# Placement of the row-maximum score products across the steps of the first attention unit

A Trainium2 kernel in raw Bass, reviewed for correctness before it was run.

## The reference

~~~python
import numpy as np
import jax
import jax.numpy as jnp
def _softmax(x, axis=-1):
    return jax.nn.softmax(x, axis=axis)
def _gelu(x):
    return jax.nn.gelu(x, approximate=True)
def _silu(x):
    return jax.nn.silu(x)
def _sigmoid(x):
    return jax.nn.sigmoid(x)
def _layernorm(x, axis=-1, eps=1e-05):
    m = jnp.mean(x, axis=axis, keepdims=True)
    v = jnp.var(x, axis=axis, keepdims=True)
    return (x - m) / jnp.sqrt(v + eps)
def _scatter_add(tgt, idx, src, axis=0):
    return tgt.at[idx].add(src)
def _segment_sum(src, seg, n):
    return jax.ops.segment_sum(src, seg, n)
kernel_name = 'mk_prb_d1_jaxref_r8_5b882e'
def setup_inputs(seed: int=0):
    np.random.seed(seed)
    _w = jnp.asarray
    def _L0_attn_setup():
        import jax, jax.numpy as jnp
        import numpy as np
        EMBED_DIM = 128
        NUM_HEADS = 16
        HEAD_DIM = EMBED_DIM // NUM_HEADS
        WL_CHANNELS = 16
        BATCH = 1
        SEQ = 128
        KERR = 2.7e-18 * 1000000.0
        SCALE = 1.0 / np.sqrt(HEAD_DIM)
        W_INIT = 0.02
        key = jax.random.key(seed)
        ks = jax.random.split(key, 7)
        x = jax.random.normal(ks[0], (BATCH, SEQ, EMBED_DIM), dtype=jnp.float32)
        Wq = jax.random.normal(ks[1], (EMBED_DIM, EMBED_DIM), dtype=jnp.float32) * W_INIT
        Wk = jax.random.normal(ks[2], (EMBED_DIM, EMBED_DIM), dtype=jnp.float32) * W_INIT
        Wv = jax.random.normal(ks[3], (EMBED_DIM, EMBED_DIM), dtype=jnp.float32) * W_INIT
        Wo = jax.random.normal(ks[4], (EMBED_DIM, EMBED_DIM), dtype=jnp.float32) * W_INIT
        bq = jnp.zeros((EMBED_DIM,), jnp.float32)
        bk = jnp.zeros((EMBED_DIM,), jnp.float32)
        bv = jnp.zeros((EMBED_DIM,), jnp.float32)
        bo = jnp.zeros((EMBED_DIM,), jnp.float32)
        phase_modulators = jax.random.normal(ks[5], (WL_CHANNELS, NUM_HEADS), dtype=jnp.float32)
        interference_weights = jnp.ones((WL_CHANNELS,), jnp.float32)
        return {'x': x, 'Wq': Wq, 'bq': bq, 'Wk': Wk, 'bk': bk, 'Wv': Wv, 'bv': bv, 'Wo': Wo, 'bo': bo, 'phase_modulators': phase_modulators, 'interference_weights': interference_weights}
    _L0_attn_in = _L0_attn_setup()
    def _L0_ffn_setup():
        import jax, jax.numpy as jnp
        import numpy as np
        B, S, D = (4, 256, 128)
        E = 8
        DFF = 512
        CAP_FACTOR = 1.25
        key = jax.random.key(seed)
        ks = jax.random.split(key, 4)
        std_gate = float(np.sqrt(0.1 / D))
        inputs = jax.random.normal(ks[0], (B, S, D), dtype=jnp.float32)
        gate_w = jax.random.normal(ks[1], (E, D), dtype=jnp.float32) * std_gate
        w1 = jax.random.normal(ks[2], (E, D, DFF), dtype=jnp.float32) * (1.0 / np.sqrt(D))
        b1 = jnp.zeros((E, DFF), dtype=jnp.float32)
        w2 = jax.random.normal(ks[3], (E, DFF, D), dtype=jnp.float32) * (1.0 / np.sqrt(DFF))
        b2 = jnp.zeros((E, D), dtype=jnp.float32)
        return {'inputs': inputs, 'gate_w': gate_w, 'w1': w1, 'b1': b1, 'w2': w2, 'b2': b2}
    _L0_ffn_in = _L0_ffn_setup()
    _d = {'L0_attn_x': _L0_attn_in['x'], 'L0_attn_Wq': _L0_attn_in['Wq'], 'L0_attn_bq': _L0_attn_in['bq'], 'L0_attn_Wk': _L0_attn_in['Wk'], 'L0_attn_bk': _L0_attn_in['bk'], 'L0_attn_Wv': _L0_attn_in['Wv'], 'L0_attn_bv': _L0_attn_in['bv'], 'L0_attn_Wo': _L0_attn_in['Wo'], 'L0_attn_bo': _L0_attn_in['bo'], 'L0_attn_phase_modulators': _L0_attn_in['phase_modulators'], 'L0_attn_interference_weights': _L0_attn_in['interference_weights'], 'L0_ffn_gate_w': _L0_ffn_in['gate_w'], 'L0_ffn_w1': _L0_ffn_in['w1'], 'L0_ffn_b1': _L0_ffn_in['b1'], 'L0_ffn_w2': _L0_ffn_in['w2'], 'L0_ffn_b2': _L0_ffn_in['b2']}
    _x0 = _d['L0_attn_x']
    _d['L0_attn_x'] = jax.random.normal(jax.random.fold_in(jax.random.key(seed), 1), (16, 256, 128), dtype=_x0.dtype)
    del _x0
    return _d
def reference(L0_attn_x, L0_attn_Wq, L0_attn_bq, L0_attn_Wk, L0_attn_bk, L0_attn_Wv, L0_attn_bv, L0_attn_Wo, L0_attn_bo, L0_attn_phase_modulators, L0_attn_interference_weights, L0_ffn_gate_w, L0_ffn_w1, L0_ffn_b1, L0_ffn_w2, L0_ffn_b2):
    def _L0_attn_ref(x, Wq, bq, Wk, bk, Wv, bv, Wo, bo, phase_modulators, interference_weights):
        import jax, jax.numpy as jnp
        import numpy as np
        EMBED_DIM = 128
        NUM_HEADS = 16
        HEAD_DIM = EMBED_DIM // NUM_HEADS
        WL_CHANNELS = 16
        BATCH = 1
        SEQ = 128
        KERR = 2.7e-18 * 1000000.0
        SCALE = 1.0 / np.sqrt(HEAD_DIM)
        W_INIT = 0.02
        B, S, E = x.shape
        H, D = (NUM_HEADS, HEAD_DIM)
        def proj(W, b):
            y = jnp.einsum('bse,ef->bsf', x, W) + b
            return y.reshape(B, S, H, D).transpose(0, 2, 1, 3)
        Q = proj(Wq, bq)
        K = proj(Wk, bk)
        V = proj(Wv, bv)
        cos_pm = jnp.cos(phase_modulators)
        def wl_step(acc, wl):
            cpm, iw = wl
            m = cpm[None, :, None, None]
            Qw = Q * m
            Kw = K * m
            scores = jnp.einsum('bhqd,bhkd->bhqk', Qw, Kw) * SCALE
            scores = scores * jnp.cos(KERR * scores * scores)
            attn = jax.nn.softmax(scores, axis=-1)
            out = jnp.einsum('bhqk,bhkd->bhqd', attn, V)
            return (acc + out * iw, None)
        acc0 = jnp.zeros((B, H, S, D), x.dtype)
        acc, _ = jax.lax.scan(wl_step, acc0, (cos_pm, interference_weights))
        combined = acc / WL_CHANNELS
        combined = combined.transpose(0, 2, 1, 3).reshape(B, S, E)
        return jnp.einsum('bse,ef->bsf', combined, Wo) + bo
    def _L0_ffn_ref(inputs, gate_w, w1, b1, w2, b2):
        import jax, jax.numpy as jnp
        import numpy as np
        B, S, D = (4, 256, 128)
        E = 8
        DFF = 512
        CAP_FACTOR = 1.25
        d_model = inputs.shape[-1]
        tokens = inputs.reshape(-1, d_model)
        T = tokens.shape[0]
        num_experts = gate_w.shape[0]
        capacity = int(np.ceil(CAP_FACTOR * T / num_experts))
        logits = jnp.einsum('td,ed->te', tokens.astype(jnp.float32), gate_w)
        probs = jax.nn.softmax(logits, axis=-1)
        expert_idx = jnp.argmax(probs, axis=-1)
        mask = jax.nn.one_hot(expert_idx, num_experts, dtype=jnp.float32)
        ranks = jnp.cumsum(mask, axis=0) - 1.0
        keep = (ranks < capacity) * mask
        pos = ranks.astype(jnp.int32)
        sec_mask = jax.nn.one_hot(pos, capacity, dtype=jnp.float32) * keep[:, :, None]
        combine_weights = probs[:, :, None] * sec_mask
        dispatch = jnp.einsum('tec,td->ecd', sec_mask, tokens)
        h = jax.nn.relu(jnp.einsum('ecd,edh->ech', dispatch, w1) + b1[:, None, :])
        expert_out = jnp.einsum('ech,ehd->ecd', h, w2) + b2[:, None, :]
        ans = jnp.einsum('tec,ecd->td', combine_weights, expert_out)
        return ans.reshape(inputs.shape)
    x = L0_attn_x
    xn = _layernorm(x, axis=-1)
    x = x + _L0_attn_ref(xn, L0_attn_Wq, L0_attn_bq, L0_attn_Wk, L0_attn_bk, L0_attn_Wv, L0_attn_bv, L0_attn_Wo, L0_attn_bo, L0_attn_phase_modulators, L0_attn_interference_weights) + _L0_ffn_ref(xn, L0_ffn_gate_w, L0_ffn_w1, L0_ffn_b1, L0_ffn_w2, L0_ffn_b2)
    return x
_drawn_inputs = setup_inputs
def setup_inputs(seed=0):
    import zlib
    import numpy as np
    out = dict(_drawn_inputs(seed))
    spreads = {'L0_attn_bq': (0.0, 0.8),
     'L0_attn_bk': (0.0, 0.8),
     'L0_attn_bv': (0.0, 0.379),
     'L0_attn_bo': (0.0, 0.1),
     'L0_attn_interference_weights': (1.0, 0.6),
     'L0_ffn_b1': (0.0, 0.585),
     'L0_ffn_b2': (0.0, 0.416)}
    factors = {'L0_attn_Wq': 8.0,
     'L0_attn_Wk': 8.0,
     'L0_attn_Wv': 8.0,
     'L0_attn_Wo': 2.913,
     'L0_attn_phase_modulators': 8.0}
    for name, (base, spread) in spreads.items():
        noise = np.random.default_rng([zlib.crc32(name.encode()), seed]).standard_normal(out[name].shape)
        drawn = base * np.exp(spread * noise) if base else spread * noise
        out[name] = jnp.asarray(drawn.astype(out[name].dtype))
    for name, factor in factors.items():
        out[name] = (out[name] * factor).astype(out[name].dtype)
    return out
~~~

## The kernel before

This version passed the check below.

Parts that the change does not touch are left out, as marked.

~~~python
import numpy as np
import concourse.bass as bass
from concourse import mybir
from contextlib import ExitStack
def attention_and_experts(nc, x, Wq, bq, Wk, bk, Wv, bv, Wo, bo, phase, weights, gate_w, w1, b1, w2, b2, out):
    f32, bf16, i32 = mybir.dt.float32, mybir.dt.bfloat16, mybir.dt.int32
    ALU, ACT, AX = mybir.AluOpType, mybir.ActivationFunctionType, mybir.AxisListType
    ds = bass.ds
    BATCH, SEQ, D = x.shape
    W, H = phase.shape
    HD = D // H
    E, _, DFF = w1.shape
    P = 128
    TOK = BATCH * SEQ
    TILES = TOK // P
    QT = SEQ // P
    SIDES = 2
    SIDE_B = BATCH // SIDES
    SIDE_TILES = TILES // SIDES
    SIDE_TOK = TOK // SIDES
    UNITS = SIDES * H
    BLK = QT * SEQ
    COLS = SIDE_B * BLK
    BANK = 512
    CAP = -(-5 * TOK // (4 * E))
    CT = CAP // P
    HC = CAP // 2
    FCH = DFF // P
    SCALE = 1.0 / np.sqrt(HD)
    KERR = 2.7e-18 * 1000000.0
    EPS = 1e-5
    PARTS = 3
    PROD = PARTS * PARTS * HD
    MAXROW = 96
    STACK = MAXROW + PARTS
    VC = 32
    OC = HD + 1
    SLOTS = VC // OC
    LEAD = (SLOTS - 1) * OC
    GR = 4
    OTW = (BANK // P) * GR
    TWO_PI = 2.0 * np.pi
# ... lines 43 to 45 left out
    ROUND = 1.5 * 2.0**23
    S_PLAIN = 0.9 * np.sqrt(2.0**-12 / KERR)
    parts_dram = nc.dram_tensor("qk_parts", (2, SIDES, D, PARTS, SIDE_TOK), bf16, kind="Internal").ap()
    slots_dram = nc.dram_tensor("dispatched", (E * CAP + TOK, D), f32, kind="Internal").ap()
    expert_dram = nc.dram_tensor("expert_out", (E * CAP, D), f32, kind="Internal").ap()
    TB = BANK // P
    NQ = TOK // BANK
    NQ_SIDE = NQ // SIDES
    CHUNKS = 4
    CH = TILES // CHUNKS
    WH = W // 2
    RING = 2
    FIRST_OF = (0, 3, 6, 8, 11, 14)
    LAST_OF = (2, 5, 7, 10, 13, 15)
    GROUPS = len(FIRST_OF)
    GROUP_OF = tuple(sum(w > last for last in LAST_OF) for w in range(W))
    DCOLS = 4 * SEQ
    ALL_CHUNKS = COLS // DCOLS
    DOPS = 7
    MANT = 2.0**23
    LOG2E = float(np.log2(np.e))
    FLOOR = -127.0 * MANT
    QUAD = (-2.20121121, 14.14633, 2.04406053, 2.66350)
    LN_FACTOR = float(np.log(2.0 * 73.88484))
    ZCOLS = 1024
    PIECES = ((W - 1, 0, 2), (W - 1, 1, 2), (W - 2, 0, 1))
    POPS = 6
    LIFT = 10
    V_DOWN = 2.0**-100
    ROOTS = (-0.07851280705355106, 12.30441024849494, 37.67976180032056)
    MANT_PART = 24.020003830677574
    LN_PIECE = float(np.log(2.0**(129 - LIFT) * V_DOWN * 73.88706912195197))
    ctx = ExitStack()
    with ctx:
        def sb(name, shape, dt=f32):
            return ctx.enter_context(nc.sbuf_tensor(name, shape, dt))
        def sem(name):
            return ctx.enter_context(nc.semaphore(name))
# ... lines 84 to 106 left out
        T = [sb(f"T{i}", [P, COLS]) for i in range(2)]
        Pr = [sb(f"Pr{i}", [P, COLS]) for i in range(RING)]
        work = sb("work", [P, 2 * CAP + 4 * DFF])
        PARTW = PARTS * BANK // 2
# ... lines 111 to 147 left out
        banks = [ctx.enter_context(nc.psum_tensor(f"bank{i}", [P, BANK], f32)) for i in range(7)]
        bank_b = ctx.enter_context(nc.psum_tensor("bank_b", [P, 2 * BANK], bf16))
# ... lines 150 to 153 left out
        LOADS = (1 + PARTS) * 16
        parts_out = [sem(f"parts_out{i}") for i in range(2)]
        small_in, const_ready = sem("small_in"), sem("const_ready")
        SMALL = 5 * 16
# ... lines 158 to 180 left out
        K_HALF = SIDE_TOK
        Q0, K0 = T[1][:, 0:K_HALF], T[1][:, K_HALF:2 * K_HALF]
        HALF_B = SIDE_B // 2
        HALF_T = SIDE_TILES // 2
        RG = P // HALF_B
# ... lines 186 to 224 left out
        GB = PART0 + 2 * NQ_SIDE
# ... lines 226 to 586 left out
        SEED = float(0x5F3759DF)
        att = ExitStack()
        with att:
            def asem(name):
                return att.enter_context(nc.semaphore(name))
            rows_in = [asem(f"rows_in{i}") for i in range(2)]
            ROWS = PARTS * 16
# ... lines 594 to 613 left out
            LOGITS = SIDE1 + NQ_SIDE
            C0 = LOGITS + 1
            QKV0 = C0 + 2
            EI = 2 + 2 * FCH + CT
            X0 = QKV0 + 3 * NQ_SIDE
            XO = X0 + E * EI
# ... lines 620 to 744 left out
                n = [ROUTED[w]]
                def link(ins):
                    n[0] += 1
                    ins.then_inc(route, 1)
                    dve.wait_ge(route, n[0])
                if w == 0:
                    dve.wait_ge(x_made, C0)
                    nc.vector.tensor_copy(logits[:, SIDE_TILES * E:], x_bank[LOGITS % 2][:, 0:SIDE_TILES * E]).then_inc(x_read, 1)
                if w == 4:
                    dve.wait_ge(x_read, C0)
                    dve.wait_ge(pool_const, 15)
                    for i in range(2):
                        dve.wait_ge(part_out[i], 32)
                    raw = logits[:, :].rearrange("p (t e) -> p t e", e=E)
                    link(nc.vector.reduce_max(r[:, 0, :], raw, AX.X))
                    nc.vector.tensor_tensor(g[0], raw, over(r[:, 0, :], E), ALU.subtract).then_inc(gate_in, 1)
                    dve.wait_ge(gate_in, 1)
                    link(nc.vector.scalar_tensor_tensor(g[2], g[0], 0.0, order8[:, :].unsqueeze(1).to_broadcast(te), ALU.is_ge, ALU.mult))
                if w == 5:
                    link(nc.vector.reduce_max(r[:, 1, :], g[2], AX.X))
                    link(nc.vector.tensor_tensor(g[3], g[2], over(r[:, 1, :], E), ALU.is_equal))
                    nc.vector.tensor_copy(maskb[:, :], lg[:, 3, :]).then_inc(mask_ready, 1)
                if w == 6:
                    dve.wait_ge(x_made, C0 + 2)
                    dve.wait_ge(gate_exp, 1)
                    link(nc.vector.tensor_copy(lg[:, 2, :], x_bank[0][:, 0:TILES * E]))
                    link(nc.vector.memset(lg[:, 0, 0:E], 0.0))
                    nc.vector.tensor_copy(lg[:, 0, E:TILES * E], x_bank[1][:, 0:(TILES - 1) * E]).then_inc(x_read, 2)
                    dve.wait_ge(x_read, C0 + 2)
                if 7 <= w < 12:
                    shift = 1 << (w - 7)
                    a, b = (0, 4) if w % 2 else (4, 0)
                    link(nc.vector.tensor_copy(lg[:, b, 0:shift * E], lg[:, a, 0:shift * E]))
                    link(nc.vector.tensor_tensor(lg[:, b, shift * E:], lg[:, a, shift * E:], lg[:, a, 0:(TILES - shift) * E], ALU.add))
                if w == 12:
                    link(nc.vector.tensor_tensor(g[5], g[2], g[4], ALU.add))
                    link(nc.vector.tensor_tensor(g[2], g[5], g[3], ALU.mult))
                    link(nc.vector.reduce_sum(r[:, 4, :], g[2], AX.X))
                if w == 13:
                    link(nc.vector.tensor_tensor(g[5], g[3], ebase[:, :].unsqueeze(1).to_broadcast(te), ALU.mult))
                    link(nc.vector.reduce_sum(r[:, 5, :], g[5], AX.X))
                    link(nc.vector.reduce_sum(r[:, 2, :], g[1], AX.X))
                    link(nc.vector.reciprocal(r[:, 3, :], r[:, 2, :]))
                if w == 14:
                    link(nc.vector.tensor_scalar(r[:, 6, :], r[:, 4, :], float(CAP), None, ALU.is_lt))
                    link(nc.vector.tensor_tensor(r[:, 7, :], r[:, 4, :], r[:, 5, :], ALU.add))
                    link(nc.vector.tensor_tensor(r[:, 8, :], r[:, 7, :], token_row[:, :], ALU.subtract))
                    link(nc.vector.tensor_tensor(r[:, 9, :], r[:, 8, :], r[:, 6, :], ALU.mult))
                    link(nc.vector.tensor_tensor(r[:, 8, :], r[:, 9, :], token_row[:, :], ALU.add))
                if w == 15:
                    nc.vector.tensor_copy(idx_scatter[:, :], r[:, 8, :]).then_inc(index_ready, 1)
                    link(nc.vector.tensor_tensor(r[:, 9, :], r[:, 7, :], r[:, 6, :], ALU.mult))
                    nc.vector.tensor_copy(idx_gather[:, :], r[:, 9, :]).then_inc(index_ready, 1)
                    nc.vector.tensor_tensor(r[:, 0, :], r[:, 3, :], r[:, 6, :], ALU.mult).then_inc(index_ready, 1)
            links = {4: 2, 5: 2, 6: 2, 7: 2, 8: 2, 9: 2, 10: 2, 11: 2, 12: 3, 13: 4, 14: 5, 15: 1}
            ROUTED = [sum(links.get(v, 0) for v in range(w)) for w in range(W)]
            def act_gate(act):
                act.wait_ge(gate_in, 1)
                nc.scalar.activation(lg[:, 1, :], lg[:, 0, :], ACT.Exp).then_inc(gate_exp, 1)
            HALF_CH = CH // 2
            def pool_scatter(pool, c, after=None):
                if c == 0:
                    pool.wait_ge(index_ready, 3)
                    pool.wait_ge(zeroed, 16 * (E * CAP * D // (P * ZCOLS)))
                for t in range(c * HALF_CH, (c + 1) * HALF_CH):
                    if after is not None:
                        pool.wait_ge(exp_done, after + 2 * (t % HALF_CH))
                    pool.indirect_dma_start(out=slots_dram, out_offset=bass.IndirectOffsetOnAxis(
                        ap=idx_scatter[:, t:t + 1], axis=0), in_=xn[:, t, :], in_offset=None).then_inc(scattered, 16)
            def sp_expert_in(sp, e, par):
                sp.dma_start(e_x[par], slots_dram[ds(e * CAP, CAP), :].rearrange("(t p) d -> p t d", p=P)).then_inc(fc_in[par], 16)
                w1_rows = w1.rearrange("e d f -> (e d) f")
                w2_rows = w2.rearrange("e f d -> (e f) d")
                sp.dma_start(e_w1[par], w1_rows[ds(e * D, D), :]).then_inc(fc_in[par], 16)
                sp.dma_start(e_w2[par], w2_rows[ds(e * DFF, DFF), :].rearrange("(f p) d -> p f d", p=P)).then_inc(fc_in[par], 16)
                sp.dma_start(e_b2[par][:, :], b2.rearrange("e d -> (e d)")[ds(e * D, D)].partition_broadcast(P)).then_inc(fc_in[par], 16)
            def sp_expert_out(sp, e):
                sp.wait_ge(x_read, (e + 1) * EI + X0)
                sp.dma_start(expert_dram[ds(e * CAP, CAP), :].rearrange("(t p) d -> p t d", p=P), e_o).then_inc(fc_out, 16)
            def pe_expert(pe, e, pair_e, par, w):
                if w >= EI:
                    return
                bank = x_bank[w % 2]
                if w == 0:
                    pe.wait_ge(fc_in[par], (pair_e + 1) * 64)
                pe.wait_ge(x_read, e * EI + (X0 + w - 1 if w else X0))
                if w < 2:
                    for t in range(w * TB, min(CT, (w + 1) * TB)):
                        ins = nc.tensor.transpose(bank[:, (t % TB) * P:(t % TB + 1) * P], e_x[par][:, t, :], ident[:, :])
                elif w < 2 + 2 * FCH:
                    f, half = (w - 2) // 2, (w - 2) % 2
                    if w == 2:
                        pe.wait_ge(x_read, e * EI + (X0 + 2))
                    ins = nc.tensor.matmul(bank[:, 0:HC], e_w1[par][:, f * P:(f + 1) * P], e_xT[:, half * HC:(half + 1) * HC],
                                           start=True, stop=True)
                else:
                    t = w - 2 - 2 * FCH
                    if t == 0:
                        pe.wait_ge(x_read, e * EI + (X0 + 2 + 2 * FCH))
                    for f in range(FCH):
                        ins = nc.tensor.matmul(bank[:, 0:D], e_h[:, f, t * P:(t + 1) * P], e_w2[par][:, f, :], start=f == 0, stop=f == FCH - 1)
                ins.then_inc(x_made, 1)
            def dve_expert(dve, e, par, w):
                if w >= EI:
                    return
                bank = x_bank[w % 2]
                dve.wait_ge(x_made, e * EI + (X0 + w + 1))
                if w < 2:
                    t0, t1 = w * TB, min(CT, (w + 1) * TB)
                    ins = nc.vector.tensor_copy(e_xT[:, t0 * P:t1 * P], bank[:, 0:(t1 - t0) * P])
                elif w < 2 + 2 * FCH:
                    f, half = (w - 2) // 2, (w - 2) % 2
                    ins = nc.vector.tensor_scalar(e_h[:, f, half * HC:(half + 1) * HC], bank[:, 0:HC],
                                                  b1_s[:, :, :].rearrange("p e f -> p (e f)")[:, ds(e * FCH + f, 1)], 0.0, ALU.add, ALU.max)
                else:
                    t = w - 2 - 2 * FCH
                    if t == 0:
                        dve.wait_ge(fc_out, e * 16 + 16)
                    ins = nc.vector.tensor_tensor(e_o[:, t, :], bank[:, 0:D], e_b2[par][:, :], ALU.add)
                ins.then_inc(x_read, 1)
            got = region[:, :].rearrange("p (t d) -> p t d", d=D)
            def pool_gather(pool, c, after=None):
                if c == 0:
                    pool.wait_ge(fc_out, 16 * (E + 1))
                for t in range(c * HALF_CH, (c + 1) * HALF_CH):
                    if after is not None:
                        pool.wait_ge(exp_done, after + 2 * (t % HALF_CH))
                    pool.indirect_dma_start(out=got[:, t, :], out_offset=None, in_=expert_dram,
                                            in_offset=bass.IndirectOffsetOnAxis(ap=idx_gather[:, t:t + 1], axis=0)
                                            ).then_inc(gathered[c // 2], 16)
            def pool_combine(pool, c):
                s = slice(c * CH, (c + 1) * CH)
                pool.wait_ge(biased, TILES)
                pool.wait_ge(gathered[c], 16 * CH)
                nc.gpsimd.tensor_tensor(got[:, s, :], got[:, s, :], over(r[:, 0, s], D), ALU.mult).then_inc(pool_comb, 1)
                pool.wait_ge(pool_comb, c + 1)
                nc.gpsimd.tensor_tensor(base[:, s, :], base[:, s, :], got[:, s, :], ALU.add).then_inc(base_ready, 1)
            hv = heads[:, :].rearrange("p (t f) -> p t f", f=D)
            hT0 = region[:, 0:BANK]
            last_T = region[:, BANK:BANK + P]
            OUT_STEPS = W // 2
            OUT_ROWS = D - HD
            OUT_AT = {(UNITS - 2, 1 + 4 * n + 2 * k): (n, 2 * k) for n in range(NQ_SIDE) for k in range(2)}
            OUT_AT.update({(UNITS - 1, 5 + 2 * n + k): (NQ_SIDE + n, 2 * k) for n in range(NQ_SIDE) for k in range(2)})
            spread_rows = T[0][:, 0:SIDE_TILES * D]
            def pe_output(pe, n, w):
                i = XO + 2 * n
                if w == 0:
                    pe.wait_ge(x_read, i)
                    if n == NQ_SIDE:
                        pe.wait_ge(summed, UNITS - 1)
                    for q in range(TB):
                        ins = nc.tensor.transpose(x_bank[0][:, q * P:(q + 1) * P], hv[:, n * TB + q, :], ident[:, :])
                    ins.then_inc(x_made, 1)
                if w == 2:
                    pe.wait_ge(x_read, i + 1)
                    for q in range(TB):
                        k = slice(0, D if n < NQ_SIDE else OUT_ROWS)
                        ins = nc.tensor.matmul(x_bank[1][:, q * D:(q + 1) * D], hT0[k, q * P:(q + 1) * P], wo_s[k, :], start=True, stop=True)
                    ins.then_inc(x_made, 1)
            def dve_output(dve, n, w):
                i = XO + 2 * n
                if w == 0:
                    dve.wait_ge(x_made, i + 1)
                    dve.wait_ge(base_ready, CHUNKS)
                    nc.vector.tensor_copy(hT0, x_bank[0][:, :]).then_inc(x_read, 1)
                if w == 2:
                    dve.wait_ge(x_made, i + 2)
                    b = base[:, n * TB:(n + 1) * TB, :]
                    nc.vector.tensor_tensor(b, b, x_bank[1][:, :].rearrange("p (t d) -> p t d", d=D), ALU.add).then_inc(x_read, 1)
            ov = out.rearrange("b (t p) d -> p (b t) d", p=P)
            def sp_output(sp):
                for n in range(NQ_SIDE):
                    sp.wait_ge(x_read, XO + 2 * n + 2)
                    sp.dma_start(ov[:, n * TB:(n + 1) * TB, :], base[:, n * TB:(n + 1) * TB, :]).then_inc(stored0, 16)
                sp.wait_ge(stored0, 16 * NQ_SIDE)
            def load_rows(sp, u, par):
                sp.wait_ge(nm_copied, u + 2)
                for i in range(PARTS):
                    sp.dma_start(Qs[par][MAXROW + i:MAXROW + i + 1, :].rearrange("a (t c) -> a t c", c=P),
                                 nm_rows[i * SIDE_TILES:(i + 1) * SIDE_TILES, :]).then_inc(rows_in[par], 16)
            def numbers(u):
                return (0, 2 * SIDE_B)[u] if u < 2 else SIDE_B * (2 * u + 1)
            def scores_at(u, w):
                if u == 0:
                    return [(1, 0, p) for p in {6: (0, 1), 7: (2, 3), 9: (4, 5), 10: (6, 7)}.get(w, ())]
                windows = ((2, 0, 2 * SIDE_B), (3, 12, 4 * SIDE_B)) if u == 1 else ((u + 2, 0, numbers(u)),)
                return [(v, no, (w - w0) * 2 + c) for v, w0, no in windows for c in range(2) if v < UNITS and 0 <= w - w0 < SIDE_B // 2]
            def turns_at(u, w):
                if u == 0:
                    return [(1, SIDE_B, p) for p in {12: (0, 1), 13: (2, 3, 4), 14: (5, 6, 7)}.get(w, ())]
                if u == 1:
                    return [(2, 3 * SIDE_B, (w - 8) * 2 + c) for c in range(2) if 8 <= w < 8 + SIDE_B // 2]
                if u == UNITS - 1 or not 4 <= w < 4 + SIDE_B:
                    return []
                return [(u + 1, numbers(u) + (SIDE_B if u + 2 < UNITS else 0), w - 4)]
            SPLIT_AFTER = {(0, 10): (1, 0), (1, 3): (2, 2 * SIDE_B), (1, 15): (3, 4 * SIDE_B)}
            def split_after(u, w):
                if u < 2:
                    return SPLIT_AFTER.get((u, w))
                return (u + 2, numbers(u)) if w == 3 and u + 2 < UNITS else None
            def wait_stack(pe, v, p):
                if v == 1 and p < SIDE_B // 2:
                    pe.wait_ge(half_in, LOADS)
                else:
                    pe.wait_ge(stack_in[v % 2], LOADS * ((v + 1) // 2))
            def pe_scores(pe, no, par, p, rr):
                pe.wait_ge(sc_read, no + p + 1)
                for qt in range(QT):
                    ins = nc.tensor.matmul(sc_bank[rr][:, qt * SEQ:(qt + 1) * SEQ], Qs[par][0:PROD, ds(p * SEQ + qt * P, P)],
                                           Ks[par][0:PROD, ds(p * SEQ, SEQ)], start=True, stop=True)
                ins.then_inc(sc_made, 1)
            def dve_scores(dve, no, par, p, rr):
                dve.wait_ge(sc_made, no + p + 1)
                nc.vector.reduce_max(negmax[par][:, ds(p * QT, QT)], sc_bank[rr][:, :].rearrange("p (t k) -> p t k", k=SEQ),
                                     AX.X, negate=True).then_inc(sc_read, 1)
            def pe_transposed(pe, no, par, p, rr):
                pe.wait_ge(sc_read, no + p + 1)
                transposed_products(par, p, rr)
            def transposed_products(par, p, rr):
                for kt in range(QT):
                    ins = nc.tensor.matmul(sc_bank[rr][:, kt * SEQ:(kt + 1) * SEQ], Ks[par][0:STACK, ds(p * SEQ + kt * P, P)],
                                           Qs[par][0:STACK, ds(p * SEQ, SEQ)], start=True, stop=True)
                ins.then_inc(sc_made, 1)
            def dve_transposed(dve, no, par, p, rr):
                dve.wait_ge(sc_made, no + p + 1)
                nc.vector.tensor_copy(T[par][:, ds(p * BANK, BANK)], sc_bank[rr][:, :]).then_inc(sc_read, 1)
            def dve_split(dve, no, u, par):
                n = SIDE_TILES
                dve.wait_ge(sc_read, no + SIDE_B + 2)
                dve.wait_ge(nm_turned, u + 1)
                nc.vector.tensor_copy(nm_parts[:, 0:n], negmax[par][:, :]).then_inc(split, 1)
                dve.wait_ge(split, 4 * u + 1)
                nc.vector.tensor_tensor(nm_rest[:, :], negmax[par][:, :], nm_parts[:, 0:n], ALU.subtract).then_inc(split, 1)
                dve.wait_ge(split, 4 * u + 2)
                nc.vector.tensor_copy(nm_parts[:, n:2 * n], nm_rest[:, :]).then_inc(split, 1)
                dve.wait_ge(split, 4 * u + 3)
                nc.vector.tensor_tensor(nm_parts[:, 2 * n:3 * n], nm_rest[:, :], nm_parts[:, n:2 * n], ALU.subtract).then_inc(split, 1)
            def pe_turn_max(pe, u, into, heads_before=0):
                if heads_before:
                    pe.wait_ge(summed, heads_before)
                pe.wait_ge(split, 4 * u + 4)
                pe.wait_ge(nm_copied, u + 1)
                nc.tensor.transpose(into[:, 0:P], nm_parts[:, :], identb[:, :]).then_inc(nm_turned, 1)
            def dve_turn_max(dve, u, source):
                if u > 1:
                    dve.wait_ge(rows_in[1 - u % 2], ROWS * (u // 2))
                dve.wait_ge(nm_turned, u + 2)
                nc.vector.tensor_copy(nm_rows[:, :], source[0:PARTS * SIDE_TILES, 0:P]).then_inc(nm_copied, 1)
            LAST_EXP = (UNITS - 1, W - 2)
            def pe_products(pe, u, par, w):
                q = GROUP_OF[w]
                slot, bank = w - FIRST_OF[q], pv_bank[q % 2]
                shares = w == W - 1 and D_CHUNKS[u] > 0
                by_vector = D_CHUNKS[u] if shares else 0
                before_last = by_vector == ALL_CHUNKS and u == UNITS - 1
                opens = w == FIRST_OF[q] if u < UNITS - 1 or w < W - 2 else before_last
                closes = w == LAST_OF[q] if u < UNITS - 1 or w < W - 2 else not before_last
                pe.wait_ge(v_staged, u + 1)
                if not shares and (u, w) != LAST_EXP:
                    pe.wait_ge(exp_done, EXPS_BEFORE[u] + w + 1)
                if opens:
                    pe.wait_ge(pv_copied, u * GROUPS + q + 1)
                for half in range(2):
                    if (u, w) == LAST_EXP:
                        pe.wait_ge(*((last_half, 1), (exp_done, EXPS_BEFORE[u] + w + 1))[half])
                    for kt in range(QT):
                        c = half * QT + kt
                        if shares and c < by_vector:
                            pe.wait_ge(d_step, D_OPS_BEFORE[u] + DOPS * (c + 1))
                        if shares and c == by_vector:
                            pe.wait_ge(exp_done, EXPS_BEFORE[u] + w + 1)
                        for j in range(GR):
                            blk = (2 * j + half) * QT + kt
                            at = LEAD + blk * VC - slot * OC
                            if shares:
                                moving = shared[:, c, j * SEQ:(j + 1) * SEQ]
                            elif (u, w) == THIRD:
                                moving = third[:, blk * SEQ:(blk + 1) * SEQ]
                            else:
                                moving = Pr[long_no(u, w) % RING][:, blk * SEQ:(blk + 1) * SEQ]
                            ins = nc.tensor.matmul(bank[VC * j:VC * (j + 1), half * SEQ:(half + 1) * SEQ], Vst[par][:, at:at + VC],
                                                   moving, start=opens and half == 0 and kt == 0,
                                                   stop=closes and half == 1 and kt == QT - 1)
                ins.then_inc(whole_done if by_vector == ALL_CHUNKS else pv_done, 1)
            wide_y = shared[:, 0:2, :].rearrange("p c k -> p (c k)")
            wide_z = shared[:, 2:4, :].rearrange("p c k -> p (c k)")
            wide_m = d_both[:, :]
            def wide_product(pe, bank, w, half, kt, V, moving, opens=False, closes=False):
                for j in range(GR):
                    blk = (2 * j + half) * QT + kt
                    at = LEAD + blk * VC - (w - FIRST_OF[GROUPS - 1]) * OC
                    ins = nc.tensor.matmul(bank[VC * j:VC * (j + 1), half * SEQ:(half + 1) * SEQ], V[:, at:at + VC], moving(j, blk),
                                           start=opens, stop=closes)
                return ins
            def pe_pass(pe, u, i, final):
                w, half, tiles = PIECES[i]
                bank = x_bank[u % 2]
                if (i, final) == (0, 0):
                    pe.wait_ge(wide_staged, 2 * (WIDE_BEFORE[u] + 1))
                    pe.wait_ge(pv_copied, (u - 1) * GROUPS + 2)
                    pe.wait_ge(x_read, X0 if u < EU else XO)
                pe.wait_ge(d_step, D_OPS_BEFORE[u] + POPS * i + (POPS if final else 1))
                source, V = ((wide_y, V_mant), (wide_z, V_one))[final]
                last = final and i == len(PIECES) - 1
                for kt in range(tiles):
                    ins = wide_product(pe, bank, w, half, kt, V, lambda j, blk: source[:, (j * tiles + kt) * SEQ:(j * tiles + kt + 1) * SEQ],
                                       opens=(i, final, kt) == (0, 0, 0), closes=bool(last and kt == tiles - 1))
                ins.then_inc(whole_done if last else pass_done, 1)
            def pe_rest(pe, u):
                w = W - 2
                pe.wait_ge(exp_done, EXPS_BEFORE[u] + w + 1)
                for c in range(PIECES[-1][2], 2 * QT):
                    half, kt = divmod(c, QT)
                    ins = wide_product(pe, x_bank[u % 2], w, half, kt, Vst[u % 2],
                                       lambda j, blk: Pr[long_no(u, w) % RING][:, blk * SEQ:(blk + 1) * SEQ])
                ins.then_inc(pv_done, 1)
            def dve_wide(dve, u, n):
                i, op = divmod(n, POPS)
                made = D_OPS_BEFORE[u] + POPS * i
                passes = 5 * WIDE_BEFORE[u]
                w, half, tiles = PIECES[i]
                cols = GR * tiles * SEQ
                y, z, m = wide_y[:, 0:cols], wide_z[:, 0:cols], wide_m[:, 0:cols]
                r_, s_, q_ = ROOTS
                if op == 0:
                    if i == 0:
                        dve.wait_ge(sc_read, scores_read(u))
                        if KINDS[u - 1] == WIDE:
                            dve.wait_ge(pass_done, passes)
                        else:
                            shared_free(dve, u)
                    else:
                        dve.wait_ge(pass_done, passes + 2 * i - 1)
                    src = T[u % 2][:, :].rearrange("p (j r) -> p j r", j=GR)[:, :, half * QT * SEQ:(half * QT + tiles) * SEQ]
                    scale = cd[:, u:u + 1] if w == W - 1 else cd_before[:, u:u + 1]
                    ins = nc.vector.tensor_scalar(y.bitcast(i32).rearrange("p (j r) -> p j r", j=GR), src, scale, -LIFT * MANT, ALU.mult, ALU.add)
                elif op == 1:
                    dve.wait_ge(d_step, made + 1)
                    ins = nc.vector.tensor_scalar(m.bitcast(i32), y.bitcast(i32), 0x007FFFFF, 0x3F800000, ALU.bitwise_and, ALU.bitwise_or)
                elif op == 2:
                    dve.wait_ge(d_step, made + 2)
                    ins = nc.vector.scalar_tensor_tensor(m, m, r_, m, ALU.add, ALU.mult)
                elif op == 3:
                    dve.wait_ge(d_step, made + 3)
                    ins = nc.vector.scalar_tensor_tensor(m, m, s_, m, ALU.add, ALU.mult)
                elif op == 4:
                    if i:
                        dve.wait_ge(pass_done, passes + 2 * i)
                    elif KINDS[u - 1] == WIDE:
                        dve.wait_ge(whole_done, WHOLE_BEFORE[u])
                    ins = nc.vector.tensor_scalar(z.bitcast(i32), y.bitcast(i32), 0x7F800000, None, ALU.bitwise_and)
                else:
                    dve.wait_ge(d_step, made + 5)
                    ins = nc.vector.scalar_tensor_tensor(z, m, q_, z, ALU.add, ALU.mult)
                ins.then_inc(d_step, 1)
            def all_products_done(eng, u):
                eng.wait_ge(pv_done, 2 + EXPS_BEFORE[u + 1])
                if D_CHUNKS[u] == ALL_CHUNKS:
                    eng.wait_ge(whole_done, WHOLE_BEFORE[u] + 1)
            def shared_free(eng, u):
                sharing = [v for v in range(u) if D_CHUNKS[v]]
                if sharing:
                    all_products_done(eng, sharing[-1])
                else:
                    eng.wait_ge(pv_done, 2 + THIRD[1] + 1)
            def dve_d_exp(dve, u, par, i):
                c, op = divmod(i, DOPS)
                made = D_OPS_BEFORE[u] + DOPS * c
                r1, s1, r2, s2 = QUAD
                half, kt = divmod(c, QT)
# ... lines 1116 to 1190 left out
            THIRD = (0, 2)
# ... lines 1192 to 1251 left out
            COPY_AT = {3: 0, 6: 1, 8: 2, 11: 3, 14: 4, 17: 5}
            TURN_AT = {4: 0, 7: 1, 9: 2, 12: 3, 15: 4, 18: 5}
            SUM_AT = {7: 0, 9: 1, 11: 2, 14: 3, 17: 4, 19: 5}
            HEADS_AT = 4
            MAX_AT = 5
            def groups_at(table, u, w):
                return [(v, table[at]) for v, at in ((u - 1, w + W), (u, w)) if v >= 0 and at in table]
            LAST = UNITS // 2 - 1
            EPAIR = 5
            EU = 2 * EPAIR
            FIRST, NORM, SIDE, ROUTE, QKV, PLAIN, EXPERT, FINAL, WIDE = range(9)
            KINDS = ([FIRST, NORM, SIDE, ROUTE, QKV, QKV] + [WIDE] * (EU - 7) + [PLAIN] + [EXPERT] * E
                     + [WIDE] * (UNITS - 3 - EU - E) + [PLAIN] + [FINAL] * 2)
            D_CHUNKS = [{FIRST: 0, NORM: 3, SIDE: 3, ROUTE: 3, QKV: 3, PLAIN: 4, EXPERT: 4, FINAL: 4, WIDE: 4}[k] for k in KINDS]
            def before(counts):
                return [sum(counts[:u]) for u in range(UNITS + 1)]
            EXPS_BEFORE = before([W - (c == ALL_CHUNKS) for c in D_CHUNKS])
            LONG_BEFORE = before([W - (c > 0) - (u == 0) for u, c in enumerate(D_CHUNKS)])
            D_OPS_BEFORE = before([POPS * len(PIECES) if k == WIDE else DOPS * c for k, c in zip(KINDS, D_CHUNKS)])
            WIDE_BEFORE = before([k == WIDE for k in KINDS])
            WHOLE_BEFORE = before([c == ALL_CHUNKS for c in D_CHUNKS])
            LONG = [EXPS_BEFORE[u] + w for u in range(UNITS) for w in range(W - (D_CHUNKS[u] > 0)) if (u, w) != THIRD]
            D_OPS_AT = {0: (0,) * W,
# ... lines 1275 to 1277 left out
            WIDE_OPS_AT = (1, 1, 0, 1, 0, 2, 1, 2, 1, 1, 1, 2, 3, 2, 0, 0)
            PASS_AT = {3: ((0, 0),), 8: ((0, 1),), 9: ((1, 0),), 12: ((1, 1),), 13: ((2, 0),)}
            D_OPS_LAST = (2, 2, 2, 2, 2, 3, 2, 2, 2, 2, 2, 2, 2, 1, 0, 0)
            def scores_read(u):
                return {1: 2 * SIDE_B, 2: 4 * SIDE_B, UNITS - 1: numbers(UNITS - 2) + SIDE_B}.get(u, numbers(u)) + 2
            def max_of(u):
                return 2 if u == 1 else u + 2
# ... lines 1285 to 1290 left out
            PARTS_AT = {0: (0,), 1: (1,), 2: (2,), 3: (3,), 4: (4, 5), 5: (6, 7)}
            def plain_tensor(pe):
# ... lines 1293 to 1298 left out
                def step(u, w, par, kind):
# ... lines 1300 to 1311 left out
                    if kind == WIDE:
                        for i, final in PASS_AT.get(w, ()):
                            pe_pass(pe, u, i, final)
                    if (u, w) in LOGITS0_AT:
# ... lines 1316 to 1322 left out
                    if kind == FIRST:
                        for m in PARTS_AT.get(w, ()):
                            pe_part(pe, m)
                        if w == 8:
# ... lines 1327 to 1369 left out
            def plain_vector(dve):
# ... lines 1371 to 1375 left out
                def step(u, w, par, kind):
# ... lines 1377 to 1382 left out
                    if kind == FIRST:
                        for m in PARTS_AT.get(w, ()):
                            dve_part(dve, m)
                    for v, q in groups_at(COPY_AT, u, w):
# ... lines 1387 to 1450 left out
            def plain_gpsimd(pool):
# ... lines 1452 to 1473 left out
                CU = EU + E + 1
# ... lines 1475 to 1562 left out
            CHAIN = 13
# ... lines 1564 to 1797 left out
_INS = ['L0_attn_x', 'L0_attn_Wq', 'L0_attn_bq', 'L0_attn_Wk', 'L0_attn_bk', 'L0_attn_Wv', 'L0_attn_bv', 'L0_attn_Wo',
        'L0_attn_bo', 'L0_attn_phase_modulators', 'L0_attn_interference_weights', 'L0_ffn_gate_w', 'L0_ffn_w1',
        'L0_ffn_b1', 'L0_ffn_w2', 'L0_ffn_b2']
def kernel(**inputs):
# ... lines 1802 to 1807 left out
    for name in _INS:
        a = _np.ascontiguousarray(inputs[name])
        arrays[f"in_{name}_dram"] = a
        args.append(nc.dram_tensor(f"in_{name}_dram", a.shape, _mybir.dt.from_np(a.dtype), kind="ExternalInput").ap())
    shape = inputs['L0_attn_x'].shape
    out = nc.dram_tensor("out_0_dram", shape, _mybir.dt.float32, kind="ExternalOutput").ap()
# ... lines 1814 to 1817 left out
~~~

## The change

The kernel interleaves a later unit's query-key scores with the current unit's softmax steps, so that TensorE and VectorE have the row maxima ready before the transposed products need them. The change moves the eight score products of unit 1 inside unit 0 from steps 6, 7, 9 and 10 to steps 8, 9, 10 and 11. That leaves the early steps to the remaining projection and part work, and packs the scores into one contiguous run just before the transposed products at steps 12 to 14.

~~~diff
--- before.py
+++ after.py
@@ -926,9 +926,9 @@
             def numbers(u):
                 return (0, 2 * SIDE_B)[u] if u < 2 else SIDE_B * (2 * u + 1)
             def scores_at(u, w):
                 if u == 0:
-                    return [(1, 0, p) for p in {6: (0, 1), 7: (2, 3), 9: (4, 5), 10: (6, 7)}.get(w, ())]
+                    return [(1, 0, p) for p in {8: (0, 1), 9: (2, 3), 10: (4, 5), 11: (6, 7)}.get(w, ())]
                 windows = ((2, 0, 2 * SIDE_B), (3, 12, 4 * SIDE_B)) if u == 1 else ((u + 2, 0, numbers(u)),)
                 return [(v, no, (w - w0) * 2 + c) for v, w0, no in windows for c in range(2) if v < UNITS and 0 <= w - w0 < SIDE_B // 2]
             def turns_at(u, w):
                 if u == 0:
~~~

## The check

The check is the build for the chip, then a run in the instruction-level simulator with its race detector on. The run must end, and the outputs must be finite and agree with the reference within bounds. The ways it can end:

A. it passes
B. a data race: two accesses to the same memory (SBUF, PSUM or DRAM) that nothing orders, a PSUM bank conflict among them
C. a semaphore race: a wait that different increments can meet, or an increment or clear that is not ordered with a wait and can change what the wait sees
D. deadlock or hang: instructions wait on each other for ever, whether the build finds the cycle, the simulator stops, or the run times out
E. NaN or inf turns up in an output or on the way
F. wrong values: finite, but they differ from the reference by more than the check allows
G. a read of memory that was never written or still holds another tile's data, or an access out of bounds
H. the build refuses the kernel: no space, an operand or instruction that the hardware rules do not allow, or a check of the builder such as low-precision accumulation
I. the chip stops the program with an error

## The review, before the run

The change edits one table, `scores_at(0, w)`. The same eight numbers are issued in the same order, two per step, now at steps 8 to 11. The risk lies in consumers whose positions are fixed by other tables.

**Score banks.** `pe_scores` writes `sc_bank[rr]` after `pe.wait_ge(sc_read, no + p + 1)`. `dve_scores` reads the bank after `dve.wait_ge(sc_made, no + p + 1)` and increments `sc_read`. Both are counted by `no + p`, not by step, so moving them keeps the bank handshake intact. No new bank conflict or race is visible.

**Operands.** `wait_stack` waits on `half_in` or `stack_in`. Issuing the scores later only makes those waits easier to meet.

**Transposed products.** `turns_at(0, w)` starts at step 12 with `no = SIDE_B = 8`. The last score is now at step 11, so the order 0..7 then 8..15 still holds on both engines.

**Split of the maxima.** This is the place to distrust. `SPLIT_AFTER = {(0, 10): (1, 0), ...}` is unchanged, so VectorE still runs `dve_split` for unit 1 with `no = 0` at step 10 of unit 0. Its first line is `dve.wait_ge(sc_read, no + SIDE_B + 2)`. With `BATCH = 16`, `SIDE_B` is 8 and the threshold is 10.

`sc_read` starts from an offset of 2, one for each initially free bank. Three lines fit that offset: the `+ 2` in this wait, the `+ 2` in `scores_read`, and `pe_scores` asking for `p + 1` over a two-bank rotation. A larger offset would let the split read `negmax` before the reductions finished, and the earlier version passed with the race detector on.

- Before the change: steps 6, 7, 9 and 10 give 8 reductions, so `sc_read` reaches 2 + 8 = 10 and the split proceeds.
- After the change: steps 8, 9 and 10 give p = 0..5, so `sc_read` reaches 2 + 6 = 8. The reductions for p = 6 and 7 are in step 11.

The shown increments of `sc_read` in this phase come from `dve_scores` and `dve_transposed`, both on VectorE. VectorE is an in-order queue, so the reductions that would raise the count to 10 stand behind the wait for 10. It waits on its own later instructions.

Part of the vector `step` body is left out, so the order inside a step has to be inferred. The other entries pair the split with the last score step: `(1, 3)` with the window at steps 0..3, `(1, 15)` with steps 12..15, and `w == 3` for later units. The entry `(1, 15)` rules out a one-step lag within the unit. The earlier version could only run if the step-10 reductions came before the step-10 split.

**How the others stop.** TensorE can still issue p = 6 (needs `sc_read` 7) and p = 7 (needs 8). Its first transposed product at step 12 then needs 8 + 0 + 1 = 9 and only 8 is present. `pe_turn_max` would also wait for `split`, which `dve_split` never increments. ScalarE, GpSimd and the row loads stall in turn behind work from these engines.

**Other classes.** Shapes, dtypes, partitions and allocations are unchanged, so there is no build refusal or bounds risk. The arithmetic is untouched. `negmax` columns for p = 6 and 7 would be unwritten at the split, but the wait prevents the read, so the stall comes before any stale or NaN data. No semaphore gains another producer.

The cure would be to move the split key to `(0, 11)` together with the scores, provided that `dve_turn_max` for unit 1 comes behind that split on VectorE.

Chances: A 3%, B 2%, C 1%, D 91%, E 0.5%, F 1%, G 1%, H 0.3%, I 0.2%.

Forecast: D.

## The result

The version deadlocked.

~~~text
DeadlockException: Deadlock detected!
simulate(): machine quiescent with 8 timeline(s) still parked — deadlock:
  core 0 I-1169: parked on SemWait { wait: SyncWait { sync_type: semaphore, id: 164, ant_name: Some("split"), wait_mode: sem_ge_imm, wait_value: Some(8), wait_reg: None }, receive_overhead_ns: 12 }
  core 0 I-139: parked on SemWait { wait: SyncWait { sync_type: semaphore, id: 166, ant_name: Some("nm_copied"), wait_mode: sem_ge_imm, wait_value: Some(3), wait_reg: None }, receive_overhead_ns: 0 }
  core 0 I-15963: parked on SemWait { wait: SyncWait { sync_type: semaphore, id: 168, ant_name: Some("pv_done"), wait_mode: sem_ge_imm, wait_value: Some(15), wait_reg: None }, receive_overhead_ns: 8 }
  core 0 I-15965: parked on DeviceAcquire { device: Engine { engine: Activation, component: WAIT_STAGE }, role: OTHER, parts: DeviceParts { mask: 65535, mode: 0 } }
  core 0 I-15967: parked on DeviceAcquire { device: Engine { engine: Activation, component: WAIT_STAGE }, role: OTHER, parts: DeviceParts { mask: 65535, mode: 0 } }
  core 0 I-17284: parked on SemWait { wait: SyncWait { sync_type: semaphore, id: 163, ant_name: Some("sc_read"), wait_mode: sem_ge_imm, wait_value: Some(10), wait_reg: None }, receive_overhead_ns: 11 }
  core 0 I-23145: parked on SemWait { wait: SyncWait { sync_type: semaphore, id: 168, ant_name: Some("pv_done"), wait_mode: sem_ge_imm, wait_value: Some(18), wait_reg: None }, receive_overhead_ns: 35 }
  core 0 I-23148: parked on DeviceAcquire { device: Engine { engine: Pool, component: WAIT_STAGE }, role: OTHER, parts: DeviceParts { mask: 65535, mode: 0 } }
  Core 0: DVE waits for an instruction of its own.
  The program has branches, so an instruction said to be still to come may never run.
  Core 0: DVE is stuck at I-17284 (EventSemaphore, just before kernel.py:976): sc_read (Sem163) is 8 and must be >= 10. DVE I-17296 (TensorReduce, kernel.py:959) would add 1, but comes 7 instructions after this wait, on the same engine; 489 more instructions would add to it.
  Core 0: SP is stuck at I-139 (DMACopy, kernel.py:924): nm_copied (Sem166) is 2 and must be >= 3. DVE I-17300 (TensorCopy, kernel.py:993) would add 1, but comes 9 instructions after I-17284, where DVE is stuck; 30 more instructions would add to it.
  Core 0: ACT is stuck at I-15963 (Activation, kernel.py:1217): pv_done (Sem168) is 14 and must be >= 15. PE I-1191 (Matmult, kernel.py:1026) would add 1, but comes 20 instructions after I-1169, where PE is stuck; 473 more instructions would add to it.
[cut]
~~~

## The repair

A later version passed the same check. Against the failing version:

~~~diff
--- before.py
+++ after.py
@@ -921,19 +921,19 @@
             def load_rows(sp, u, par):
                 sp.wait_ge(nm_copied, u + 2)
                 for i in range(PARTS):
                     sp.dma_start(Qs[par][MAXROW + i:MAXROW + i + 1, :].rearrange("a (t c) -> a t c", c=P),
                                  nm_rows[i * SIDE_TILES:(i + 1) * SIDE_TILES, :]).then_inc(rows_in[par], 16)
             def numbers(u):
                 return (0, 2 * SIDE_B)[u] if u < 2 else SIDE_B * (2 * u + 1)
             def scores_at(u, w):
                 if u == 0:
-                    return [(1, 0, p) for p in {8: (0, 1), 9: (2, 3), 10: (4, 5), 11: (6, 7)}.get(w, ())]
+                    return [(1, 0, p) for p in {7: (0, 1), 8: (2, 3), 9: (4, 5), 10: (6, 7)}.get(w, ())]
                 windows = ((2, 0, 2 * SIDE_B), (3, 12, 4 * SIDE_B)) if u == 1 else ((u + 2, 0, numbers(u)),)
                 return [(v, no, (w - w0) * 2 + c) for v, w0, no in windows for c in range(2) if v < UNITS and 0 <= w - w0 < SIDE_B // 2]
             def turns_at(u, w):
                 if u == 0:
                     return [(1, SIDE_B, p) for p in {12: (0, 1), 13: (2, 3, 4), 14: (5, 6, 7)}.get(w, ())]
                 if u == 1:
                     return [(2, 3 * SIDE_B, (w - 8) * 2 + c) for c in range(2) if 8 <= w < 8 + SIDE_B // 2]
                 if u == UNITS - 1 or not 4 <= w < 4 + SIDE_B:
                     return []
~~~

## Why

The fault is a step number shared by two tables, of which only one was changed. `scores_at(0, w)` became `{8: (0, 1), 9: (2, 3), 10: (4, 5), 11: (6, 7)}`, while `SPLIT_AFTER = {(0, 10): (1, 0), ...}` still places unit 1's split at step 10 of unit 0. The last two row-maximum reductions, p = 6 and 7, therefore fall one step after the split that needs them.

`dve_split` begins with `dve.wait_ge(sc_read, no + SIDE_B + 2)`. With `no = 0` and `SIDE_B = 8` the threshold is 10, which is the value the tool prints. Each `dve_scores` ends in `.then_inc(sc_read, 1)`. The semaphore starts this count at 2, and steps 8, 9 and 10 hold six reductions, so it reads 2 + 6 = 8. The tool prints "sc_read (Sem163) is 8 and must be >= 10".

In VectorE's code order the waiter comes first. The wait I-17284 stands ahead of the TensorReduce I-17296, which the tool names as one that would add to `sc_read` and which "comes 7 instructions after this wait, on the same engine". The waiter thus waits for an instruction behind it in its own queue. The tool says it directly: "DVE waits for an instruction of its own." It also warns that the program has branches. That does not help here, because nothing behind the wait can start.

The other parked instructions follow from that one:

- TensorE stands at `split` >= 8, which is `pe.wait_ge(split, 4 * u + 4)` in `pe_turn_max` with u = 1. The four increments of `split` that unit 1 needs come from `dve_split`, behind I-17284.
- The row load on SP waits for `nm_copied` >= 3, which is `u + 2` for u = 1. The copy I-17300 that would add it comes nine instructions after I-17284.
- ScalarE waits for `pv_done` >= 15, which the TensorE matmul I-1191 would add, 20 instructions after I-1169. I-23145 at `pv_done` >= 18, by its number a Pool instruction, also waits for TensorE's products.
- The entries parked on WAIT_STAGE for Activation and Pool are on the two engines that hold those waits.

The repair changes one line, to `{7: (0, 1), 8: (2, 3), 9: (4, 5), 10: (6, 7)}`. The entry that matters is `10: (6, 7)`. All eight reductions are again placed no later than step 10, so the count reaches 2 + 8 = 10 and the unchanged wait is met.

This is a cure. The wait still guards the read of `negmax`, and the data it guards is now produced before it in program order. For this wait, p = 0 to 5 have to come in order and no later than step 10; how early they may stand depends on lines that are left out. The version before the change used 6, 7 and 9 for them and passed as well. The other lines of the repair's hunk are context.

Some things stay open. The `step` bodies are partly left out, so the order inside a step is inferred: both passing versions need the step-10 reductions ahead of the split. The output does not show whether TensorE had already issued the products for p = 6 and 7 when it parked. It also does not show in which step `pe_turn_max` for unit 1 stands. The increment that makes up the starting value of `sc_read` is not printed either.

## On a chip

It would hang on a chip too: VectorE's queue is strict FIFO according to the Trainium skill's PSUM page, so a semaphore wait cannot be met by an instruction queued behind it on the same engine. The skill's page on debugging hangs lists an unsatisfiable set of semaphore waits as a cause of kernel hangs, which fits a run ending in a timeout; a chip run is not shown (not run).

## The review in hindsight

The forecast was right, and the deciding step was comparing the unchanged `SPLIT_AFTER` key with the new table. The count of 2 + 6 = 8 against a threshold of 10 is exactly what the tool printed. The inference about the order within a step, from the entry `(1, 15)` and from the earlier passing version, was also sound.

Two secondary statements were weaker. The review said of TensorE that "Its first transposed product at step 12 then needs 8 + 0 + 1 = 9 and only 8 is present", as the place where it stops. The run shows TensorE parked earlier, at `split` >= 8 in `pe_turn_max`, which the review named only as an additional wait.

The proposed cure, to "move the split key to `(0, 11)`", is not run and was not checked against that same wait. If TensorE's turn for unit 1 stands before the step-11 products, TensorE would wait for a split that needs TensorE's own later products. The call site is left out, so this stays open. Keeping the last scores at step 10, as the repair does, avoids the question.

## What to carry to other kernels

When a change moves producers in a hand-written step schedule, list every other table keyed by the same step numbers and check each consumer's place again. For each wait, count the increments that lie ahead of it in program order on the engines that make them. If the missing ones stand behind the wait on the same in-order engine, the kernel hangs, however correct the semaphore thresholds are.
